# A change to a kernel

A Trainium2 kernel in raw Bass. Each change is traced through the code before it is run; then its result is given, and at the end why.

## The inputs

From the reference program:

~~~python
kernel_name = 'mk_seq_preln_d1_jaxref_r4_1a1d56'
~~~

The reference program's inputs, by name, type and shape:

~~~text
L0_attn_x: float32 [2, 1024, 512]
L0_attn_w_norm: float32 [512]
L0_attn_W_in: float32 [512, 2048]
L0_attn_conv_w: float32 [4, 1024]
L0_attn_conv_b: float32 [1024]
L0_attn_W_xp: float32 [1024, 160]
L0_attn_W_dt: float32 [128, 1024]
L0_attn_b_dt: float32 [1024]
L0_attn_A_log: float32 [1024, 16]
L0_attn_D: float32 [1024]
L0_attn_W_out: float32 [1024, 512]
L0_ffn_norm_w: float32 [512]
L0_ffn_router_w: float32 [32, 512]
L0_ffn_w1: float32 [32, 512, 512]
L0_ffn_w2: float32 [32, 256, 512]
L0_ffn_sg: float32 [512, 512]
L0_ffn_su: float32 [512, 512]
L0_ffn_sd: float32 [512, 512]
~~~

## The kernel

This version passes the check below. Parts that the changes do not touch are left out, as marked.

~~~python
from contextlib import ExitStack
import numpy as np
import concourse.bass as bass
from concourse import mybir
ALU = mybir.AluOpType
ACT = mybir.ActivationFunctionType
AX = mybir.AxisListType
F32 = mybir.dt.float32
F16 = mybir.dt.float16
I32 = mybir.dt.int32
U32 = mybir.dt.uint32
P = 128
NB, LEN, DM = 2, 1024, 512
T = NB * LEN
TT = T // P
DI, NS, DR, KW = 1024, 16, 128, 4
KC = DM // P
DC = DI // P
SEG = 512
# ... lines 20 to 24 left out
E, FI, TOPK = 32, 256, 4
ROW = DM + E
FC = FI // P
SH = 512
NT = T * TOPK // P + E
RING = 4
FREE_FROM = 18048
PASS = 4
EPS_LN, EPS_RMS_A, EPS_RMS_F = 1e-5, 1e-5, 1e-6
EXP_TABLES = "natural_log_exp_and_others"
class Chain:
    def __init__(self, eng, sem, base=0):
        self.eng, self.sem, self.base, self.n = eng, sem, base, 0
    def add(self, ins):
        ins.then_inc(self.sem, 1)
        self.n += 1
    def settle(self):
        self.eng.wait_ge(self.sem, self.base + self.n)
class Memory:
    def __init__(self, nc, offset):
        self.nc, self.free, self.home = nc, offset, {}
    def size(self, shape, dt):
        n = 2 if dt == F16 else 4
        for extent in shape[1:]:
            n *= extent
        return (n + 31) // 32 * 32
    def new(self, name, shape, dt=F32):
        self.home[name] = self.free
        self.free += self.size(shape, dt)
        return self.nc.alloc_sbuf_tensor_at(name, shape, dt, offset=self.home[name])
    def over(self, name, first, shape, dt=F32, skip=0):
        self.home[name] = self.home[first] + skip
        return self.nc.alloc_sbuf_tensor_at(name, shape, dt, offset=self.home[name])
def constants(nc, c, ctx, dram):
    sb = lambda name, shape, dt=F32: ctx.enter_context(nc.sbuf_tensor(name, shape, dt))
    c.ident, c.ones, c.tri = sb("ident", [P, P]), sb("ones", [P, P]), sb("tri", [P, P])
    made = ctx.enter_context(nc.semaphore("const_made"))
    with nc.Block() as block:
        @block.gpsimd
        def _(eng):
            eng.memset(c.ident[:], 0.0).then_inc(made, 1)
            eng.memset(c.ones[:], 1.0).then_inc(made, 1)
            eng.wait_ge(made, 2)
            eng.affine_select(out=c.ident[:], in_=c.ident[:], compare_op=ALU.not_equal, fill=1.0, base=0,
                              pattern=[[-1, P]], channel_multiplier=1).then_inc(made, 1)
            eng.affine_select(out=c.tri[:], in_=c.ones[:], compare_op=ALU.is_gt, fill=0.0, base=0,
                              pattern=[[1, P]], channel_multiplier=-1).then_inc(made, 1)
            eng.wait_ge(made, 4)
def front(nc, c, dram):
    ctx = ExitStack()
    with ctx:
        def sem(name):
            return ctx.enter_context(nc.semaphore(name))
        bank = [ctx.enter_context(nc.psum_tensor(f"bank{i}", [P, SEG], F32)) for i in range(8)]
        da, du_ps, y_ps, work = bank[0:4], bank[4], bank[5], bank[6:8]
        mem = Memory(nc, FREE_FROM)
        new, over = mem.new, mem.over
        h = new("h", [P, NQ, Q, SEG])
        b_rep, c_rep = new("b_rep", [P, NS, SEG]), new("c_rep", [P, NS, SEG])
# ... lines 84 to 102 left out
        c.base = over("base", "h", [P, TT, DM])
        c.norm_f = new("norm_w_f", [P, KC])
        w_r = new("w_router", [P, KC, E])
        w_g, w_u = over("w_sg", "xnT", [P, KC, SH]), over("w_su", "xnT", [P, KC, SH], skip=KC * SH * 4)
        w_d = over("w_sd", "w_in", [P, SH // P, DM])
        flT = over("flat_T", "b_rep", [P, TT, KC, P])
        flat = over("flat_rows", "xa", [P, 2 * ST, DM])
        gs, act = over("gate_silu", "delta", [P, 2, SH]), over("act_shared", "zs", [P, 2, SH])
        actT = over("act_shared_T", "spl", [P, 2, SH // P, P])
        blank = over("blank_row", "w_out", [P, ROW])
        eps_f = new("eps_f", [P, 1])
        f_st6, f_mv = new("f_st6", [P, NSEG, ST, 6]), new("f_mv", [P, NSEG, ST, 2])
        f_lnv, f_rvar, f_ms = new("f_lnv", [P, ST]), new("f_rvar", [P, ST]), new("f_ms", [P, ST])
        f_rstd, f_rrms, f_nmean = new("f_rstd", [P, NSEG, ST]), new("f_rrms", [P, ST]), new("f_nmean", [P, ST])
        f_scale, f_bias = new("f_scale", [P, NSEG, ST]), new("f_bias", [P, NSEG, ST])
# ... lines 118 to 125 stand in the diff
            placed_at[0] += mem.size(shape, dt)
            assert placed_at[0] <= mem.size([P, 2, DC, SEG], F32)
            return tensor
        c.slot_token = inside("slot_token", [P, NT + RING])
        c.tile_ring, c.tile_need = inside("tile_ring", [1, NT], I32), inside("tile_need", [1, NT], I32)
        c.expert_end = inside("expert_end", [1, E], I32)
        c.rows_sent = inside("rows_sent", [1, 1], I32)
        c.tile_wait = inside("tile_wait", [1, NT], I32)
        c.pass_live = inside("pass_live", [1, NT // PASS + 2], I32)
        mx, sm = inside("mx", [P, TT]), inside("sm", [P, TT])
        prob = inside("prob", [P, TT, E])
        top = inside("top", [P, TT, 8])
# ... lines 138 to 145 stand in the diff
        off = inside("off", [P, E])
        NM = T // P
        posn, hit = inside("posn", [P, TT, E]), inside("hit", [P, TT, E])
        cmp = over("cmp", "hit", [P, E, NM])
        lo_i, hi_i = inside("lo_i", [P, TT * TOPK], I32), inside("hi_i", [P, TT * TOPK], I32)
        dest_i = inside("dest_i", [P, TT * TOPK], I32)
        lo, hi = inside("lo", [P, TT * TOPK]), inside("hi", [P, TT * TOPK])
        iota_i, iota = inside("iota_i", [P, P], I32), inside("iota", [P, P])
        tok_i, tok, tok1 = inside("tok_i", [P, TT], I32), inside("tok", [P, TT]), inside("tok1", [P, TT])
        thr_i, thr = inside("thr_i", [P, NM], I32), inside("thr", [P, NM])
        assert T <= 2048
        iota_h = inside("iota_h", [P, P], F16)
        ecmp, etile = inside("ecmp", [P, E]), inside("etile", [P, 1])
        eprev, same = inside("eprev", [P, 1]), inside("same", [P, 1])
        pair_i, pair_f = inside("pair_i", [1, NT], I32), inside("pair_f", [1, NT])
        wait_f = inside("wait_f", [1, NT])
# ... lines 162 to 167 left out
        gu_ps = [(bank[0], bank[1]), (bank[2], bank[3])]
        LISTED = E + 2 * NT
        names = ("const_ready small_loaded aneg_ready diag_ready xp_loaded out_loaded stat_done mv_chain mv_ready ln_chain "
                 "rvar_ready ms_ready rrms_ready scales_ready pool_chain xn_ready tap_done "
                 "conv_chain xs_ready bcd_written sp_chain sp_ready delta_ready "
                 "du_made du_ready bq_made b3_made da_ready scan_done state_saved weighed cmul_done y_summed gate_done "
                 "xr_ready").split()
        S = {n: sem("m_" + n) for n in names}
# ... lines 176 to 181 left out
        xb_loaded = [sem(f"m_xb_loaded{u}") for u in range(2)]
        x1_stored = [sem(f"m_x1_stored{u}") for u in range(2)]
        work_full = [sem(f"m_work_full{u}") for u in range(2)]
# ... lines 185 to 193 stand in the diff
        small = [(norm_w[:], dram.w_norm), (a_neg[:], dram.a_log), (conv_w[:], dram.conv_w),
                 (conv_b[:], dram.conv_b), (b_dt[:], dram.b_dt), (d_skip[:], dram.d_skip),
                 (c.norm_f[:], dram.norm_w), (w_r[:], dram.router_w)]
        shared = [(w_g[:], dram.sg), (w_u[:], dram.su), (w_d[:], dram.sd)]
# ... lines 198 to 245 left out
            gaps[3].insert(0, ("dt", (g + 2) // DC, g + 2, 0))
            return [[it for it in gap if 0 <= it[1] < NSEG] for gap in gaps]
        opening = [("turn", 0, i, 0) for i in range(ST)] + [("in", 0, j, 0) for j in range(DC)]
# ... lines 249 to 267 stand in the diff
        for it in opening + [it for g in range(LAST + 1) for gap in gap_items(g) for it in gap] + closing:
            key = it[:3]
            if it[0] in UNBANKED:
# ... lines 271 to 279 left out
        def filled(eng, kind, s, i):
            u, n = where[kind, s, i]
# ... lines 282 to 286 left out
        def gap_of(g, gap, kind, half=0):
# ... lines 288 to 292 left out
        with nc.Block() as block:
            @block.sync
            def _(eng):
                def load_in(n):
# ... lines 297 to 300 left out
                    eng.dma_start(w_in[:, n % 2], dram.w_in_x[n % DC]).then_inc(in_loaded[n % 2], 16)
                def load_res(g):
# ... lines 303 to 306 left out
                    eng.dma_start(w_res[:, g % 2], dram.w_in_res[g % DC]).then_inc(res_loaded[g % 2], 16)
                def load_dt(g):
# ... lines 309 to 312 left out
                    eng.dma_start(w_dt[:, g % 2], dram.w_dt[g % DC]).then_inc(dt_loaded[g % 2], 16)
                def load_xa(kind, s, i):
# ... lines 315 to 323 left out
                    eng.dma_start(xa[:, n % 2], dram.x[s * ST + i]).then_inc(xa_loaded[n % 2], 16)
                def load_xb(s, i):
                    n = s * ST + i
                    after(eng, x1_stored[n % 2], 16 * (n // 2))
                    eng.dma_start(xb[:, n % 2], dram.x[n]).then_inc(xb_loaded[n % 2], 16)
                def store_x1(s, i):
                    n = s * ST + i
                    read(eng, "out", s, i)
                    eng.dma_start(dram.x1[n], xb[:, n % 2]).then_inc(x1_stored[n % 2], 16)
# ... lines 333 to 359 left out
                for i in range(ST):
                    eng.dma_start(h[:, 0, i, :], dram.x[i]).then_inc(x_loaded[0], 16)
# ... lines 362 to 365 left out
                for i in range(ST):
                    eng.dma_start(h[:, 1, i, :], dram.x[ST + i]).then_inc(x_loaded[1], 16)
                load_xa("turn", 1, 0)
                load_xa("turn", 1, 1)
                eng.dma_start(w_xp[:], dram.w_xp).then_inc(S["xp_loaded"], 16)
# ... lines 371 to 374 left out
                    load_res(g)
                write_bc(0)
                for q in range(NQ):
# ... lines 378 to 386 stand in the diff
                load_dt(2)
                for g in range(LAST + 1):
                    s, d = divmod(g, DC)
# ... lines 390 to 425 left out
                def load_x1(q):
# ... lines 427 to 429 left out
                    eng.dma_start(c.base[:, q * ST:(q + 1) * ST, :], dram.x1_seg[q]).then_inc(f_loaded[q], 16)
                def reload_xb(i):
                    filled(eng, "out", NSEG - 1, i - 2)
                    n = (NSEG - 1) * ST + i
                    eng.dma_start(xb[:, n % 2], dram.x[n]).then_inc(xb_loaded[n % 2], 16)
                def store_flat(g):
                    eng.wait_ge(F["flat_ready"], (g + 1) * ST)
                    a = g % 2 * ST
                    eng.dma_start(dram.flat_seg[g], flat[:, a:a + ST, :]).then_inc(flat_stored[g % 2], 16)
                def load_w1(e):
                    eng.wait_ge(S["cmul_done"], LAST * NQ + e + 1)
                    eng.dma_start(c.w1r[:, e], dram.w1[e]).then_inc(c.w_landed[e], 16)
                def store_base(i):
                    read(eng, "dn", 0, i)
                    eng.dma_start(dram.out[i], c.base[:, i, :]).then_inc(c.base_stored, 16)
# ... lines 445 to 459 left out
                for e in range(RING):
                    eng.dma_start(c.w2r[:, e], dram.w2[e]).then_inc(c.w_landed[e], 16)
                store_flat(3)
# ... lines 463 to 469 stand in the diff
            def _(eng):
                eng.preload_act_table_set(EXP_TABLES)
# ... lines 472 to 479 left out
                def root_mean(s):
                    eng.wait_ge(S["ms_ready"], s + 1)
                    after(eng, S["scales_ready"], s)
# ... lines 483 to 485 left out
                def normed(s, i):
                    if s >= NSEG:
                        return
                    eng.wait_ge(S["scales_ready"], s + 1)
# ... lines 490 to 629 left out
                def last_out(i):
                    ps, taken = filled(eng, "out", NSEG - 1, i)
                    eng.activation(c.base[:, (NSEG - 1) * ST + i, :], ps[:], ACT.Copy).then_inc(taken, 1)
# ... lines 633 to 639 left out
                def flat_root(g):
                    eng.wait_ge(F["ms_ready"], g + 1)
                    after(eng, F["scales_ready"], g)
# ... lines 643 to 645 left out
                def flat_row(t):
                    g, i = divmod(t, ST)
                    eng.wait_ge(F["scales_ready"], g + 1)
                    if g >= 2:
                        eng.wait_ge(flat_stored[g % 2], 16 * (g // 2))
                        filled(eng, "ft", 0, t - 2 * ST)
                    eng.activation(flat[:, t % (2 * ST), :], c.base[:, t, :], ACT.Identity, scale=f_scale[:, g, i:i + 1],
                                   bias=f_bias[:, g, i:i + 1]).then_inc(F["flat_ready"], 1)
                def base_row(t):
                    g, i = divmod(t, ST)
                    eng.wait_ge(F["flat_ready"], t + 1)
# ... lines 657 to 663 stand in the diff
                    ps, taken = filled(eng, "at", 0, i)
                    if i >= 2:
                        filled(eng, "dn", 0, i - 2)
# ... lines 667 to 696 left out
                eng.activation(prob[:], prob[:], ACT.Exp).then_inc(F["exp_done"], 1)
# ... lines 698 to 705 left out
            def _(eng):
# ... lines 707 to 751 left out
                def spread(g, q):
# ... lines 753 to 761 left out
                    eng.tensor_tensor(h[:, q, a:b], du_ps[:].unsqueeze(1).to_broadcast([P, b - a, SEG]),
                                      b_rep[:, Q * q + a:Q * q + b, :], ALU.mult).then_inc(S["bq_made"], 1)
# ... lines 764 to 772 left out
                def gate(g):
                    if g < 0:
                        return
                    s, d = divmod(g, DC)
                    x = xs[:, s % 2, d, :]
                    eng.wait_ge(S["y_summed"], g * NQ + NQ)
                    read(eng, "z", s, g)
                    eng.tensor_tensor(x, y_ps[:], zs[:, g % 2], ALU.mult).then_inc(S["gate_done"], 1)
# ... lines 781 to 808 left out
                def flat_stat(t):
# ... lines 810 to 814 left out
                    eng.bn_stats(f_st6[:, g, i, :], c.base[:, t, :]).then_inc(F["stat"], 1)
# ... lines 816 to 820 left out
                def flat_turned(t):
                    ps, taken = filled(eng, "ft", 0, t)
                    eng.tensor_tensor(flT[:, t], ps[:].rearrange("p (k t) -> p k t", k=KC),
# ... lines 824 to 829 stand in the diff
                def add(i):
                    ps, taken = filled(eng, "dn", 0, i)
                    eng.wait_ge(F["base_made"], i + 1)
                    eng.tensor_tensor(c.base[:, i, :], c.base[:, i, :], ps[:], ALU.add).then_inc(taken, 1)
                ch = Chain(eng, F["chain"])
                row = lambda ap, n: ap.unsqueeze(2).to_broadcast([P, ap.shape[1], n])
                def route_scores():
                    eng.wait_ge(F["logits_done"], 1)
                    logits = logit_ps[:].rearrange("p (t e) -> p t e", t=TT)
# ... lines 839 to 845 stand in the diff
                    ch.add(eng.memset(cum[:, 0, :], 0.0))
                    ch.add(eng.memset(c.slot_token[:, NT:], 0.0))
                    eng.wait_ge(F["exp_done"], 1)
                    ch.add(eng.tensor_reduce(sm[:], prob[:], AX.X, ALU.add))
# ... lines 850 to 852 left out
                    ch.add(eng.tensor_tensor(prob[:], prob[:], row(sm[:], E), ALU.mult))
                    ch.settle()
                    for t in range(TT):
                        ch.add(eng.max(top[:, t, :], prob[:, t, :]))
                    ch.settle()
                def route_ids():
                    for t in range(TT):
                        ch.add(eng.max_index(top_i[:, t, :], top[:, t, :], prob[:, t, :]))
# ... lines 861 to 865 left out
                def route_mask():
                    ex = iota[:, 0:E].unsqueeze(1).to_broadcast([P, TT, E])
                    for k in range(TOPK):
                        ch.add(eng.tensor_tensor(oh[:, k], ex, row(idx[:, :, k], E), ALU.is_equal))
                    ch.settle()
                    ch.add(eng.tensor_tensor(mask[:], oh[:, 0], oh[:, 1], ALU.add))
                    ch.add(eng.tensor_tensor(hit[:], oh[:, 2], oh[:, 3], ALU.add))
                    ch.settle()
                    ch.add(eng.tensor_tensor(mask[:], mask[:], hit[:], ALU.add))
                    for t in range(TT):
                        ch.settle()
                        ch.add(eng.tensor_tensor(cum[:, t + 1, :], cum[:, t, :], mask[:, t, :], ALU.add))
                    ch.settle()
                    eng.memset(hit[:], 0.0).then_inc(F["mask_ready"], 1)
# ... lines 880 to 887 stand in the diff
                    ch.settle()
                    ch.add(eng.tensor_tensor(cmp[:], row(cnt[:], NM), thr[:].unsqueeze(1).to_broadcast([P, E, NM]), ALU.is_gt))
                    ch.settle()
# ... lines 891 to 896 left out
                    ch.add(eng.tensor_tensor(off[:], end[:], nt[:], ALU.subtract))
                    ch.add(eng.tensor_scalar(ecmp[:], end[:], tok[:, 0:1], None, ALU.is_le))
                    ch.settle()
# ... lines 900 to 912 stand in the diff
                    ch.add(eng.tensor_scalar(pair_i[:], pair_i[:], 254, None, ALU.bitwise_and))
                    ch.settle()
                    ch.add(eng.tensor_copy(pair_f[:], pair_i[:]))
                    ch.add(eng.tensor_scalar(off[:], off[:], float(P), None, ALU.mult))
                    ch.settle()
                def route_places():
                    ch.add(eng.tensor_tensor(posn[:], rank_ps[:].rearrange("p (t e) -> p t e", t=TT),
                                             off[:].unsqueeze(1).to_broadcast([P, TT, E]), ALU.add))
# ... lines 921 to 926 left out
                def route_tables():
# ... lines 928 to 941 left out
                    ch.add(eng.scalar_tensor_tensor(wait_f[:], count_ps[0:1, E + NT:E + 2 * NT], -16.0, pair_f[:],
# ... lines 943 to 954 left out
                    ch.add(eng.tensor_scalar(c.rows_sent[:], passes[:], float(16 * PASS // 2), None, ALU.mult))
                    ch.add(eng.tensor_scalar(c.tile_ring[:], c.tile_ring[:], RING - 1, None, ALU.bitwise_and))
                def route_hot(t):
                    if t >= HOT:
                        eng.wait_ge(F["placed"], t - HOT + 1)
                    for k in range(TOPK):
                        n = t * TOPK + k
                        eng.tensor_scalar(oh_lo[:, t % HOT, k], iota_h[:], lo[:, n:n + 1], None, ALU.is_equal)\
                            .then_inc(F["hot_ready"], 1)
                        eng.tensor_scalar(oh_hi[:, t % HOT, k], iota_h[:, 0:NT], hi[:, n:n + 1], tok1[:, t:t + 1],
                                          ALU.is_equal, ALU.mult).then_inc(F["hot_ready"], 1)
# ... lines 966 to 972 stand in the diff
                    for u in range(PASS):
                        eng.tensor_copy(c.which[:, u:u + 1], c.slot_token[:, u:u + 1]).then_inc(F["which_ready"], 1)
                def route(i):
                    if i == 0:
                        route_mask()
                    elif i == 1:
                        route_counts()
                    elif i == 2:
                        route_places()
                    elif i == 3:
                        route_tables()
                    elif i < 8:
# ... lines 985 to 1006 left out
                mult(0)
                route_ids()
# ... lines 1009 to 1014 stand in the diff
            def _(eng):
                eng.memset(eps_ln[:], EPS_LN)
# ... lines 1017 to 1019 left out
                eng.memset(blank[:], 0.0).then_inc(F["blank_made"], 1)
# ... lines 1021 to 1026 left out
                def scales(s):
# ... lines 1028 to 1035 left out
                    eng.tensor_tensor(n_bias[:, s, :], nmean[:], n_scale[:, s, :], ALU.mult).then_inc(S["scales_ready"], 1)
# ... lines 1037 to 1044 left out
                def spread(g, q):
# ... lines 1046 to 1053 left out
                    eng.tensor_tensor(h[:, q, a:b], du[:].unsqueeze(1).to_broadcast([P, b - a, SEG]),
                                      b_rep[:, Q * q + a:Q * q + b, :], ALU.mult).then_inc(S["b3_made"], 1)
# ... lines 1056 to 1094 left out
                def flat_scales(g):
# ... lines 1096 to 1101 left out
                    eng.tensor_tensor(f_bias[:, g, :], f_nmean[:], f_scale[:, g, :], ALU.mult).then_inc(F["scales_ready"], 1)
                for g in range(NSEG):
                    flat_square(g)
                    flat_scales(g)
                filled(eng, "out", NSEG - 1, ST - 1)
# ... lines 1107 to 1112 stand in the diff
                filled(eng, "ft", 0, TT - 1)
                eng.wait_ge(c.weights_stored, 16)
                for u in range(PASS):
                    eng.wait_ge(F["which_ready"], u + 1)
                    eng.wait_ge(c.held_done, u + 1)
                    eng.tensor_tensor(c.held[:], c.ones[:, 0:1], c.ones[:, 0:1], ALU.mult).then_inc(c.held_done, 1)
                    eng.indirect_dma_start(out=c.xg[:, u, :], out_offset=None, in_=dram.flat,
                                           in_offset=bass.IndirectOffsetOnAxis(ap=c.which[:, u:u + 1], axis=0))\
                        .then_inc(c.gathered[u], 16)
            @block.tensor
            def _(eng):
# ... lines 1124 to 1127 left out
                def run(it):
                    kind, s, i, half = it
# ... lines 1130 to 1164 left out
                    elif kind == "out":
                        eng.wait_ge(S["out_loaded"], 16)
                        eng.wait_ge(S["gate_done"], s * DC + (half + 1) * (DC // 2))
                        for d in range(half * DC // 2, (half + 1) * DC // 2):
                            eng.matmul(out[:], xs[:, s % 2, d, i * P:(i + 1) * P], w_out[:, d, :], start=(d == 0), stop=False)
                        if half:
                            n = s * ST + i
                            eng.wait_ge(S["xr_ready"], n + 1)
                            eng.matmul(out[:], c.ident[:], xb[:, n % 2], start=False, stop=True).then_inc(work_full[u], 1)
# ... lines 1174 to 1180 left out
                    elif kind == "dt":
# ... lines 1182 to 1184 left out
                    elif kind == "ft":
                        eng.wait_ge(F["flat_ready"], i + 1)
                        for k in range(KC):
                            ins = eng.transpose(out[:, k * P:(k + 1) * P], flat[:, i % (2 * ST), k * P:(k + 1) * P], c.ident[:])
                        ins.then_inc(work_full[u], 1)
                    elif kind == "lg":
                        eng.wait_ge(S["small_loaded"], NSM)
                        read(eng, "ft", 0, i)
                        for k in range(KC):
                            ins = eng.matmul(logit_ps[:, i * E:(i + 1) * E], flT[:, i, k, :], w_r[:, k, :],
# ... lines 1195 to 1208 stand in the diff
                            ins = eng.transpose(out[:, k * P:(k + 1) * P], act[:, i % 2, k * P:(k + 1) * P], c.ident[:])
                        ins.then_inc(work_full[u], 1)
                    elif kind == "dn":
                        read(eng, "at", 0, i)
# ... lines 1213 to 1215 left out
                    elif kind == "rt" and i == 1:
                        eng.wait_ge(F["mask_ready"], 1)
                        eng.matmul(rank_ps[:], c.tri[:], mask[:].rearrange("p t e -> p (t e)"), start=True, stop=False)
                        eng.matmul(rank_ps[:], c.ones[:], cum[:, 0:TT, :].rearrange("p t e -> p (t e)"), start=False, stop=True)
                        eng.matmul(count_ps[:, 0:E], c.ones[:], cum[:, TT, :], start=True, stop=True).then_inc(F["counted"], 1)
                    elif kind == "rt" and i == 2:
                        eng.wait_ge(F["tiles_ready"], 2)
# ... lines 1223 to 1225 left out
                    elif kind == "rt" and 5 <= i < 5 + TT // HOT:
                        for t in range((i - 5) * HOT, (i - 4) * HOT):
# ... lines 1228 to 1232 left out
                            ins.then_inc(F["placed"], 1)
# ... lines 1234 to 1254 left out
def experts(nc, c, dram):
    ctx = ExitStack()
    with ctx:
        U = PASS
# ... lines 1259 to 1262 left out
        which, held, gathered, xg = c.which, c.held, c.gathered, c.xg
        mem = Memory(nc, c.late)
        sb = mem.new
# ... lines 1266 to 1272 stand in the diff
        y = sb("y", [P, U, DM])
        names = ("which_ready xT_done xT_ready h_done silu_done act_ready aT_done aT_ready y_done y_ready "
                 "expert_ready share_ready sent").split()
        S = {n: ctx.enter_context(nc.semaphore("e_" + n)) for n in names}
# ... lines 1277 to 1279 left out
        def tiles(eng, body):
            with eng.Fori(0, NT // U) as r:
                with eng.If(live(eng, r + 1) > 0):
                    for p in range(0, U, 2):
                        body(r, p)
        with nc.Block() as block:
            @block.sync
            def _(eng):
                for e in range(RING - 1):
                    eng.wait_ge(c.w_landed[e], 32)
                    eng.sem_inc(S["expert_ready"], 1)
                with eng.Fori(0, E // RING - 1) as r:
                    for u in range(RING):
# ... lines 1293 to 1295 left out
                        eng.dma_start(c.w1r[:, u], dram.w1[ds].rearrange("a p k n -> (a p) k n")).then_inc(c.w_landed[u], 16)
                        eng.dma_start(c.w2r[:, u], dram.w2[ds].rearrange("a p k n -> (a p) k n")).then_inc(c.w_landed[u], 16)
                        prev = (u - 1) % RING
                        eng.wait_ge(c.w_landed[prev], r * 32 + (32 if u == 0 else 64))
                        eng.sem_inc(S["expert_ready"], 1)
                eng.wait_ge(c.w_landed[RING - 1], E // RING * 32)
                eng.sem_inc(S["expert_ready"], 1)
            @block.gpsimd
            def _(eng):
                eng.sem_inc(S["sent"], U)
                def gather(r, u):
                    eng.wait_ge(S["xT_done"], r * U + (u + 1))
                    eng.wait_ge(S["which_ready"], r * U + (u + 1))
                    eng.wait_ge(c.held_done, r * U + (u + 1))
                    eng.tensor_tensor(held[:], c.ones[:, 0:1], c.ones[:, 0:1], ALU.mult).then_inc(c.held_done, 1)
                    eng.indirect_dma_start(out=xg[:, u, :], out_offset=None, in_=dram.flat,
                                           in_offset=bass.IndirectOffsetOnAxis(ap=which[:, u:u + 1], axis=0))\
                        .then_inc(gathered[u], 16)
                def scatter(r, u):
                    j = r * U + u
                    eng.wait_ge(S["y_ready"], j + (1 + 2))
                    if not (isinstance(j, int) and j < 2):
                        eng.wait_ge(added[u % 2], r * (8 * U) + u // 2 * 16)
                    if not (isinstance(j, int) and j == 0):
                        eng.wait_ge(added[1 - u % 2],
                                    eng.value_load(c.tile_wait[0:1, bass.ds(j, 1)], min_val=16, max_val=8 * NT))
                    eng.wait_ge(S["sent"], j + U)
# ... lines 1323 to 1352 left out
            def _(eng):
                eng.sem_inc(S["aT_ready"], 2)
                def pair(r, p):
                    for i in (0, 1):
                        j = r * U + (p + i)
                        eng.wait_ge(S["h_done"], j + 1)
                        eng.wait_ge(S["act_ready"], j + 1)
                        eng.activation(gs[:, i], h_ps[i][:, 0:FI], ACT.Silu).then_inc(S["silu_done"], 1)
                    for i in (0, 1):
                        j = r * U + (p + i)
                        eng.wait_ge(S["aT_done"], j + (1 + 2))
                        eng.activation(aT[:, i], aT_ps[i][:, 0:FI].rearrange("p (k t) -> p k t", k=FC), ACT.Copy)\
                            .then_inc(S["aT_ready"], 1)
                tiles(eng, pair)
            @block.vector
# ... lines 1368 to 1374 stand in the diff
                    eng.tensor_tensor(xT[:, i], xT_ps[i][:].rearrange("p (k t) -> p k t", k=KC),
                                      c.norm_f[:].unsqueeze(2).to_broadcast([P, KC, P]), ALU.mult).then_inc(S["xT_ready"], 1)
                def pair(r, p):
                    for i in (0, 1):
                        j = r * U + (p + i)
                        eng.wait_ge(S["silu_done"], j + 1)
                        eng.wait_ge(S["aT_done"], j + 1)
                        eng.tensor_tensor(act[:, i], gs[:, i], h_ps[i][:, FI:2 * FI], ALU.mult).then_inc(S["act_ready"], 1)
                    for i in (0, 1):
                        rows_out(r * U + (p + i + 2), i)
                    for i in (0, 1):
                        j = r * U + (p + i)
                        need = eng.value_load(c.tile_need[0:1, bass.ds(j, 1)], min_val=1, max_val=E)
                        eng.wait_ge(gathered[p + i], r * 16 + 16)
                        eng.tensor_scalar(share[:, p + i:p + i + 1], xg[:, p + i, bass.ds(need + (DM - 1), 1)], 0.0, None,
                                          ALU.add).then_inc(S["share_ready"], 1)
                        eng.tensor_scalar(which[:, p + i:p + i + 1], c.slot_token[:, bass.ds(r * U + (p + i + U), 1)], 0.0, None,
                                          ALU.add).then_inc(S["which_ready"], 1)
                    for i in (0, 1):
                        j = r * U + (p + i)
                        eng.wait_ge(S["y_done"], j + 2)
                        eng.wait_ge(S["share_ready"], j + 1)
                        eng.wait_ge(S["sent"], j + 3)
# ... lines 1398 to 1409 stand in the diff
                    eng.wait_ge(gathered[p + i], pass_ * 16 + 16)
                    eng.wait_ge(S["xT_ready"], j + 1)
                    for k in range(KC):
                        ins = eng.transpose(xT_ps[i][:, k * P:(k + 1) * P], xg[:, p + i, k * P:(k + 1) * P], c.ident[:])
                    ins.then_inc(S["xT_done"], 1)
                def pair(r, p):
                    ring = []
                    for i in (0, 1):
                        j = r * U + (p + i)
                        ring.append(eng.value_load(c.tile_ring[0:1, bass.ds(j, 1)], min_val=0, max_val=RING - 1))
                        need = eng.value_load(c.tile_need[0:1, bass.ds(j, 1)], min_val=1, max_val=E)
                        eng.wait_ge(S["expert_ready"], need)
                        eng.wait_ge(S["xT_ready"], j + (1 + 2))
                        eng.wait_ge(S["act_ready"], j + 1)
# ... lines 1424 to 1427 left out
                    for i in (0, 1):
                        rows_in(r * U + (p + i + 2), (p + 2) % U, i, r + (p + 2) // U)
                    for i in (0, 1):
                        j = r * U + (p + i)
                        eng.wait_ge(S["act_ready"], j + (1 + 2))
                        eng.wait_ge(S["aT_ready"], j + 1)
                        for k in range(FC):
                            ins = eng.transpose(aT_ps[i][:, k * P:(k + 1) * P], act[:, i, k * P:(k + 1) * P], c.ident[:])
                        ins.then_inc(S["aT_done"], 1)
                    for i in (0, 1):
                        j = r * U + (p + i)
                        eng.wait_ge(S["aT_ready"], j + (1 + 2))
                        eng.wait_ge(S["y_ready"], j + 1)
                        for k in range(FC):
# ... lines 1442 to 1449 stand in the diff
        pass
    c = Shared()
    with ExitStack() as ctx:
        constants(nc, c, ctx, dram)
        c.w_landed = [ctx.enter_context(nc.semaphore(f"w_landed{u}")) for u in range(RING)]
        c.gathered = [ctx.enter_context(nc.semaphore(f"e_gathered{u}")) for u in range(PASS)]
        c.held_done = ctx.enter_context(nc.semaphore("e_held"))
        c.base_stored = ctx.enter_context(nc.semaphore("base_stored"))
        c.weights_stored = ctx.enter_context(nc.semaphore("weights_stored"))
        front(nc, c, dram)
        experts(nc, c, dram)
class Dram:
    pass
def tensors(nc, arrays):
    def given(name):
        a = arrays[name]
        return nc.dram_tensor("in_" + name, a.shape, mybir.dt.from_np(a.dtype), kind="ExternalInput").ap()
# ... lines 1467 to 1470 left out
    d.b_dt, d.d_skip, d.a_log = given("b_dt"), given("d_skip"), given("a_log")
    d.w_xp, d.w_dt, d.w_out = given("w_xp"), given("w_dt"), given("w_out")
    d.norm_w, d.router_w = given("norm_w"), given("router_w")
# ... lines 1474 to 1483 stand in the diff
    d.x1_seg = d.x1.rearrange("(s t) p n -> s p t n", t=ST)
    return d
def kernel(**inputs):
    import concourse.bacc as bacc
    from concourse.bass_utils import run_bass_kernel_spmd as run
    g = {k: np.asarray(v) for k, v in inputs.items()}
# ... lines 1490 to 1492 left out
    w_in = a("W_in").reshape(KC, P, 2, DC, P)
    arrays = {
        "x": cont(a("x").reshape(TT, P, DM)),
# ... lines 1496 to 1511 left out
    dram = tensors(nc, arrays)
# ... lines 1513 to 1515 left out
~~~

## The check

Each version is built for the chip and then run in the instruction-level simulator with its race detector on. The run must end, and the outputs must be finite and agree with the reference within bounds. A version can fail by a data race, a semaphore race, a deadlock, NaN or inf, wrong values, a read of memory that it has not written, or a refusal by the build. The simulator fills memory that was never written with NaN and refuses most reads of bytes that still belong to an earlier tile. The race detector takes semaphore waits and drains, with what follows from them, as order. Queue order serves between TensorE's matmuls and transposes, except in the row-tile case below; on another engine it does not order a compute instruction's write after an earlier compute instruction's read, whatever the distance. It also counts as data races, when nothing orders them, two engines on one PSUM bank and 32-partition quadrant, reads included; two matmuls from different row tiles of one tiling mode into one bank and quadrant; and two Pool instructions in which different Q7 cores both read or both write the same 16 partitions, the cores being counted from each operand's start partition. A wait on an engine's compute instruction covers its earlier compute instructions. Most reads of SBUF or PSUM bytes last written under another tensor's name are refused, padding included.

## Change 1, to the kernel above

~~~diff
--- before.py
+++ after.py
@@ -118,8 +118,9 @@
         fr_scale, fr_bias = new("fr_scale", [P, NSEG, ST]), new("fr_bias", [P, NSEG, ST])
         c.w1r, c.w2r = over("w1_ring", "c_rep", [P, RING, KC, 2 * FI]), over("w2_ring", "w_out", [P, RING, FC, DM])
         c.xg = over("xg", "xa", [P, PASS, ROW])
+        c.xT = over("xT", "b_rep", [P, 2, KC, P])
         c.which, c.held = new("which", [P, PASS], I32), new("held", [P, 1])
-        c.late = mem.home["b_rep"]
+        c.late = mem.home["b_rep"] + mem.size([P, 2, KC, P], F32)
         placed_at = [0]
         def inside(name, shape, dt=F32):
             tensor = mem.over(name, "xs", shape, dt, skip=placed_at[0])
@@ -138,8 +139,7 @@
         top_i = inside("top_i", [P, TT, 8], U32)
         idx = inside("idx", [P, TT, TOPK])
         dest = inside("dest", [P, TT, TOPK])
-        wfull = inside("wfull", [P, TT, E])
-        trash, miss = inside("trash", [P, 1]), inside("miss", [P, NT])
+        trash_i, trash, miss = inside("trash_i", [P, NT], I32), inside("trash", [P, NT]), inside("miss", [P, NT])
         oh = inside("oh", [P, TOPK, TT, E])
         mask, cum = inside("mask", [P, TT, E]), inside("cum", [P, TT + 1, E])
         cnt, nt, end, zero = inside("cnt", [P, E]), inside("nt", [P, E]), inside("end", [P, E]), inside("zero", [P, E])
@@ -185,9 +185,9 @@
         work_free = [sem(f"m_work_free{u}") for u in range(2)]
         x_loaded = [sem(f"m_x_loaded{u}") for u in range(2)]
         f_names = ("blank_made blank_stored shared_loaded stat mv_ready ln_chain rvar_ready ms_ready rrms_ready pool_chain "
-                   "scales_ready flat_ready base_made logits_done gu_done silu_done act_ready "
+                   "scales_ready flat_ready base_made logits_done gate_done up_done silu_done act_ready "
                    "iota_made chain max_ready exp_done mask_ready weights_ready counted tiles_ready tiles_turned hot_ready "
-                   "placed which_ready").split()
+                   "placed which_ready xt_done").split()
         F = {n: sem("f_" + n) for n in f_names}
         f_loaded = [sem(f"f_loaded{q}") for q in range(NSEG - 1)]
         flat_stored = [sem(f"f_flat_stored{u}") for u in range(2)]
@@ -249,19 +249,21 @@
         opening += [("bc", 0, 0, 0), ("bc", 0, 0, 1), ("dtr", 0, 0, 0), ("dtr", 0, 0, 1), ("turn", 1, 0, 0)]
         opening += [("dt", 0, 0, 0), ("z", 0, 0, 0), ("dt", 0, 1, 0)]
         HALVED = ("out", "dtr", "bc")
-        UNBANKED = ("lg", "gu", "rt")
+        UNBANKED = ("lg", "gate", "up", "xt", "rt")
         def closing_items():
             last = lambda i, half: ("out", NSEG - 1, i, half)
-            ft, lg, gu = (lambda t: ("ft", 0, t, 0)), (lambda t: ("lg", 0, t, 0)), (lambda i: ("gu", 0, i, 0))
+            ft, lg, xt = (lambda t: ("ft", 0, t, 0)), (lambda t: ("lg", 0, t, 0)), (lambda u: ("xt", 0, u, 0))
+            gate, up = (lambda i: ("gate", 0, i, 0)), (lambda i: ("up", 0, i, 0))
             at, dn, rt = (lambda i: ("at", 0, i, 0)), (lambda i: ("dn", 0, i, 0)), (lambda i: ("rt", 0, i, 0))
             items = [last(0, 0), last(0, 1), last(1, 0), ft(0), last(1, 1), ft(1), last(2, 0), ft(2), lg(0), last(2, 1),
                      ft(3), lg(1), last(3, 0), ft(4), lg(2), ft(5), last(3, 1), ft(6), lg(3), ft(7)]
             for t in range(4, 8):
                 items += [lg(t), ft(t + 4)]
             items += [lg(t) for t in range(8, 12)]
-            items += [gu(0), ft(12), ft(13), lg(12), ft(14), lg(13), ft(15), lg(14), lg(15)]
+            items += [gate(0), up(0), ft(12), ft(13), lg(12), ft(14), lg(13), ft(15), lg(14), lg(15)]
             for i in range(TT):
-                items += ([gu(i + 1)] if i + 1 < TT else []) + [at(i), dn(i), rt(i)]
+                items += [gate(i + 1), at(i), up(i + 1)] if i + 1 < TT else [at(i), xt(0), xt(1)]
+                items += [dn(i), rt(i)]
             return items
         closing = closing_items()
         where, uses, held, turn = {}, [0, 0], None, 0
@@ -378,9 +380,10 @@
                     load_b(0, q)
                     load_c(0, q)
                 eng.wait_ge(F["blank_made"], 1)
-                eng.dma_start(dram.flat[T:T + P, :], blank[:]).then_inc(F["blank_stored"], 16)
-                eng.dma_start(dram.out[TT], blank[:, 0:DM]).then_inc(F["blank_stored"], 16)
-                eng.wait_ge(F["blank_stored"], 32)
+                for n in range(2):
+                    eng.dma_start(dram.flat[T + n * P:T + (n + 1) * P, :], blank[:]).then_inc(F["blank_stored"], 16)
+                    eng.dma_start(dram.out[TT + n], blank[:, 0:DM]).then_inc(F["blank_stored"], 16)
+                eng.wait_ge(F["blank_stored"], 64)
                 eng.dma_start(w_out[:], dram.w_out).then_inc(S["out_loaded"], 16)
                 load_in(DC)
                 load_in(DC + 1)
@@ -463,7 +466,7 @@
                 for i in range(3):
                     store_base(i)
                 eng.wait_ge(F["weights_ready"], 1)
-                eng.dma_start(dram.flat_w, wfull[:]).then_inc(c.weights_stored, 16)
+                eng.dma_start(dram.flat_w, prob[:]).then_inc(c.weights_stored, 16)
                 for i in range(3, TT):
                     store_base(i)
             @block.scalar
@@ -657,7 +660,7 @@
                     x = c.base[:, t, :]
                     eng.activation(x, x, ACT.Identity, scale=fr_scale[:, g, i:i + 1], bias=fr_bias[:, g, i:i + 1])                        .then_inc(F["base_made"], 1)
                 def silu_gate(i):
-                    eng.wait_ge(F["gu_done"], i + 1)
+                    eng.wait_ge(F["gate_done"], i + 1)
                     after(eng, F["act_ready"], i - 1)
                     eng.activation(gs[:, i % 2], gu_ps[i % 2][0][:], ACT.Silu).then_inc(F["silu_done"], 1)
                 def act_turned(i):
@@ -824,6 +827,7 @@
                                       c.norm_f[:].unsqueeze(2).to_broadcast([P, KC, P]), ALU.mult).then_inc(taken, 1)
                 def mult(i):
                     eng.wait_ge(F["silu_done"], i + 1)
+                    eng.wait_ge(F["up_done"], i + 1)
                     if i >= 2:
                         filled(eng, "at", 0, i - 2)
                     eng.tensor_tensor(act[:, i % 2], gs[:, i % 2], gu_ps[i % 2][1][:], ALU.mult).then_inc(F["act_ready"], 1)
@@ -839,7 +843,7 @@
                     ch.add(eng.tensor_reduce(mx[:], logits, AX.X, ALU.max))
                     ch.settle()
                     eng.tensor_tensor(prob[:], logits, row(mx[:], E), ALU.subtract).then_inc(F["max_ready"], 1)
-                    eng.wait_ge(F["iota_made"], 3)
+                    eng.wait_ge(F["iota_made"], 4)
                     for a, b in ((iota, iota_i), (iota_h, iota_i), (tok, tok_i), (thr, thr_i)):
                         ch.add(eng.tensor_copy(a[:], b[:]))
                     ch.add(eng.memset(zero[:], 0.0))
@@ -880,8 +884,8 @@
                 def route_counts():
                     ch.add(eng.tensor_tensor(prob[:], prob[:], row(sm[:], E), ALU.mult))
                     ch.settle()
-                    eng.tensor_tensor(wfull[:], prob[:], mask[:], ALU.mult).then_inc(F["weights_ready"], 1)
-                    ch.add(eng.tensor_scalar(trash[:], tok[:, 0:1], float(T + 1), None, ALU.add))
+                    eng.tensor_tensor(prob[:], prob[:], mask[:], ALU.mult).then_inc(F["weights_ready"], 1)
+                    ch.add(eng.tensor_copy(trash[:], trash_i[:]))
                     ch.add(eng.tensor_scalar(tok1[:], tok[:], 1.0, None, ALU.add))
                     eng.wait_ge(F["counted"], 1)
                     ch.add(eng.tensor_copy(cnt[:], count_ps[:, 0:E]))
@@ -900,13 +904,13 @@
                     ch.add(eng.tensor_reduce(etile[:], ecmp[:], AX.X, ALU.add))
                     ch.settle()
                     ch.add(eng.tensor_scalar(ecmp[:], end[:], tok[:, 0:1], None, ALU.is_lt))
-                    ch.add(eng.tensor_scalar(same[:], etile[:], float(E), None, ALU.is_lt))
+                    ch.add(eng.tensor_scalar(same[:], etile[:], float(E), None, ALU.is_ge))
                     ch.settle()
                     ch.add(eng.tensor_reduce(eprev[:], ecmp[:], AX.X, ALU.add))
                     ch.settle()
                     ch.add(eng.tensor_tensor(eprev[:], eprev[:], etile[:], ALU.is_equal))
                     ch.settle()
-                    eng.tensor_tensor(same[:], same[:], eprev[:], ALU.mult).then_inc(F["tiles_ready"], 1)
+                    eng.tensor_tensor(same[:], same[:], eprev[:], ALU.max).then_inc(F["tiles_ready"], 1)
                     eng.tensor_scalar(etile[:], etile[:], float(E - 1), None, ALU.min).then_inc(F["tiles_ready"], 1)
                     ch.add(eng.tensor_scalar(pair_i[:], iota_i[0:1, 0:NT], 1, None, ALU.add))
                     ch.settle()
@@ -966,7 +970,7 @@
                 def route_list():
                     eng.wait_ge(F["placed"], TT)
                     slots = count_ps[:, LISTED:LISTED + NT]
-                    ch.add(eng.tensor_scalar(miss[:], slots, 0.0, trash[:], ALU.is_equal, ALU.mult))
+                    ch.add(eng.scalar_tensor_tensor(miss[:], slots, 0.0, trash[:], ALU.is_equal, ALU.mult))
                     ch.settle()
                     ch.add(eng.scalar_tensor_tensor(c.slot_token[:, 0:NT], slots, -1.0, miss[:], ALU.add, ALU.add))
                     ch.settle()
@@ -1009,6 +1013,11 @@
                 for i in range(TT):
                     if i + 1 < TT:
                         mult(i + 1)
+                    if i == TT - 1:
+                        for u in (0, 1):
+                            eng.wait_ge(F["xt_done"], u + 1)
+                            eng.tensor_tensor(c.xT[:, u], gu_ps[0][u][:].rearrange("p (k t) -> p k t", k=KC),
+                                              c.norm_f[:].unsqueeze(2).to_broadcast([P, KC, P]), ALU.mult)
                     add(i)
                     route(i)
             @block.gpsimd
@@ -1107,6 +1116,7 @@
                 eng.iota(iota_i[:], pattern=[[1, P]], base=0, channel_multiplier=0).then_inc(F["iota_made"], 1)
                 eng.iota(tok_i[:], pattern=[[P, TT]], base=0, channel_multiplier=1).then_inc(F["iota_made"], 1)
                 eng.iota(thr_i[:], pattern=[[P, NM]], base=0, channel_multiplier=0).then_inc(F["iota_made"], 1)
+                eng.iota(trash_i[:], pattern=[[0, NT // 2], [P, 2]], base=T + 1, channel_multiplier=1).then_inc(F["iota_made"], 1)
                 eng.sem_inc(c.held_done, 1)
                 for u in range(2):
                     eng.wait_ge(flat_stored[u], 32)
@@ -1195,14 +1205,20 @@
                                              start=(k == 0), stop=(k == KC - 1))
                         if i == TT - 1:
                             ins.then_inc(F["logits_done"], 1)
-                    elif kind == "gu":
+                    elif kind in ("gate", "up"):
                         eng.wait_ge(F["shared_loaded"], 16 * len(shared))
                         read(eng, "ft", 0, i)
                         after(eng, F["act_ready"], i - 1)
-                        for w, to in ((w_g, gu_ps[i % 2][0]), (w_u, gu_ps[i % 2][1])):
-                            for k in range(KC):
-                                ins = eng.matmul(to[:], flT[:, i, k, :], w[:, k, :], start=(k == 0), stop=(k == KC - 1))
-                        ins.then_inc(F["gu_done"], 1)
+                        w, to, made = {"gate": (w_g, gu_ps[i % 2][0], "gate_done"), "up": (w_u, gu_ps[i % 2][1], "up_done")}[kind]
+                        for k in range(KC):
+                            ins = eng.matmul(to[:], flT[:, i, k, :], w[:, k, :], start=(k == 0), stop=(k == KC - 1))
+                        ins.then_inc(F[made], 1)
+                    elif kind == "xt":
+                        eng.wait_ge(c.gathered[i], 16)
+                        eng.wait_ge(F["act_ready"], TT - 1)
+                        for k in range(KC):
+                            ins = eng.transpose(gu_ps[0][i][:, k * P:(k + 1) * P], c.xg[:, i, k * P:(k + 1) * P], c.ident[:])
+                        ins.then_inc(F["xt_done"], 1)
                     elif kind == "at":
                         eng.wait_ge(F["act_ready"], i + 1)
                         for k in range(SH // P):
@@ -1266,7 +1282,7 @@
         into = sb("into", [P, U], I32)
         share = sb("share", [P, U])
         sent = sb("sent", [P, 1])
-        xT = sb("xT", [P, 2, KC, P])
+        xT = c.xT
         gs = sb("gs", [P, 2, FI])
         act = sb("act", [P, 2, FI])
         aT = sb("aT", [P, 2, FC, P])
@@ -1368,7 +1384,7 @@
             def _(eng):
                 eng.sem_inc(S["act_ready"], 2)
                 eng.sem_inc(S["y_ready"], 2)
-                eng.sem_inc(S["xT_ready"], 2)
+                eng.sem_inc(S["xT_ready"], 2 + 2)
                 eng.sem_inc(S["which_ready"], U)
                 def rows_out(j, i):
                     eng.wait_ge(S["xT_done"], j + (1 + U))
@@ -1398,12 +1414,10 @@
                         eng.tensor_scalar(into[:, p + i:p + i + 1], c.slot_token[:, bass.ds(j, 1)], 0.0, None, ALU.add)
                         eng.tensor_scalar(y[:, p + i, :], y_ps[i][:], share[:, p + i:p + i + 1], None, ALU.mult)\
                             .then_inc(S["y_ready"], 1)
-                for i in (0, 1):
-                    rows_out(i, i)
                 tiles(eng, pair)
             @block.tensor
             def _(eng):
-                eng.sem_inc(S["xT_done"], U)
+                eng.sem_inc(S["xT_done"], U + 2)
                 eng.sem_inc(S["aT_done"], 2)
                 eng.sem_inc(S["y_done"], 1)
                 def rows_in(j, p, i, pass_):
@@ -1442,8 +1456,6 @@
                             ins = eng.matmul(y_ps[i][:], aT[:, i, k, :], c.w2r[:, bass.ds(ring[i], 1), k, :].rearrange("p a n -> p (a n)"),
                                              start=(k == 0), stop=(k == FC - 1))
                         ins.then_inc(S["y_done"], 1)
-                for i in (0, 1):
-                    rows_in(i, 0, i, 0)
                 tiles(eng, pair)
 def build(nc, dram):
     class Shared:
@@ -1474,10 +1486,10 @@
     d.sg, d.su, d.sd = given("sg"), given("su"), given("sd")
     d.w1, d.w2 = given("w1"), given("w2")
     d.bcd = nc.dram_tensor("bcd", (NB * HALVES, 2 * NS, SEG), F32, kind="Internal").ap()
-    d.out = nc.dram_tensor("out", (TT + 1, P, DM), F32, kind="ExternalOutput").ap()
+    d.out = nc.dram_tensor("out", (TT + 2, P, DM), F32, kind="ExternalOutput").ap()
     d.out_rows = d.out.rearrange("t p n -> (t p) n")
     d.x1 = nc.dram_tensor("x1", (TT, P, DM), F32, kind="Internal").ap()
-    d.flat = nc.dram_tensor("flat", (T + P, ROW), F32, kind="Internal").ap()
+    d.flat = nc.dram_tensor("flat", (T + 2 * P, ROW), F32, kind="Internal").ap()
     d.flat_seg = d.flat[0:T, 0:DM].rearrange("(s t p) n -> s p t n", t=ST, p=P)
     d.flat_w = d.flat[0:T, DM:ROW].rearrange("(t p) e -> p t e", p=P)
     d.x_seg = d.x.rearrange("(s t) p n -> s p t n", t=ST)
~~~

### Trace

1. Hunks in order.
- `c.xT` laid over `b_rep`, 4,096 bytes; `c.late` moves up 4,096.
- `wfull` goes; `trash_i` [P, NT] I32 is added and `trash` widens to [P, NT].
- `gu_done` splits into `gate_done`/`up_done`; `xt_done` is added.
- The closing list has `gate(i+1), at(i), up(i+1)`, with `xt(0), xt(1)` after `at(15)`.
- Two blank blocks are stored to `flat` and `out`; the wait becomes 64.
- `flat_w` is stored from `prob`.
- `silu_gate` waits `gate_done`; `mult` also waits `up_done`.
- `iota_made` wait becomes 4.
- `prob` is masked in place; `trash` is copied from `trash_i`.
- `same` becomes (etile >= E) max (eprev == etile).
- `miss` uses a two-tensor form.
- Vector writes `c.xT` at i = 15; Pool gains an iota; PE gains `xt`.
- `experts` takes `c.xT`, seeds `xT_ready` 4 and `xT_done` 6, and drops the opening `rows_in`/`rows_out`.
- `out` and `flat` each gain 128 rows.

2. Bytes of `xT`. `flT` starts at `b_rep` and each tile takes KC*P*4 = 2,048 bytes, so `xT` covers `flT[:, 0:2]`. Could a reader of these still run? They are read by `lg`, `gate` and `up` of items 0 and 1 on PE. Vector writes `xT` after `xt_done`, incremented by a much later PE instruction, and a wait covers the earlier ones. The experts' private tensors start after it, so no new overlap arises: 4,096 bytes left the experts' list and `late` moved by the same amount. The name is unique, because `experts` reuses the handle.

3. Gate/up split. `gate(i)` and `up(i)` both call `after(act_ready, i - 1)`, so mult(i-2), last reader of that pair of banks, is done. While scalar reads `gu_ps[i%2][0]`, PE may write `gu_ps[i%2][1]`, a different bank. `mult` reads bank [1] after `up_done` i+1. For i = 1, PE runs gate(1), at(0), up(1); at(0) needs act_ready 1, which needs gate(0), up(0), silu(0), all issued before. Vector's mult(1) needs up(1), which needs only at(0) ahead of it, then add(0) follows dn(0). A middle trip, i = 8: mult(9) also waits at(7), earlier on PE. No cycle.

4. Is `xt` a deadlock? PE waits `gathered[i]` 16, before dn(15). The gather needs `which_ready` 1 and 2 from `route_list`, `weights_stored`, `flat_stored` 32 and ft(15). `route_list` waits `placed` 16, raised by PE items rt(5) up to 4+TT//HOT. Vector reaches the `xt_done` wait at i = 15, after route(14). The line that calls `route_list`, and HOT, are left out. A call at or before i = 14 leaves no cycle, and nothing printed puts it at 15: the branch `elif i < 8` covers four hot steps, so the list would follow soon after. `weights_stored` follows weights_ready from route(1), after three base stores; no tie to dn(15).

5. PSUM for `xt`. `act_ready` >= 15 means mult(14) is complete, and its silu before it; item 15 uses the odd pair. PE writes bank 0 then bank 1; Vector reads bank 0 only after `xt_done` 1 and bank 1 after 2. Later PE work goes to work or routing banks. The left-out lines place `logit_ps`, `rank_ps` and `count_ps`; the gate/up banks already ran beside them.

6. The `xT` write has no increment. Who orders it before the experts' matmul? Next on Vector is `add(15)`, which increments `taken`; sync's `store_base(15)` waits on that through `read(eng, "dn", 0, i)`. That completion covers the earlier `xT` writes, and sync then joins the end of the block before PE enters the next one. Ordered.

7. Experts' counts. `xT_done` = U + tiles turned, now 6 at entry. rows_out(2) waits 2+5 = 7, met by PE's turn of tile 2. gather for pass 1, slot 0 waits 5: tile 0 was turned in front. The share read of `xg[:, 0]` is held by `which_ready` 5, issued after it on Vector. `xT_ready` seed 4: pair 0 waits 3 and 4, met; rows_in(2) waits 3, met, and no earlier tile used its `xT_ps` in this block; rows_in(4) waits 5, which is rows_out(2). rows_out(2) overwrites `xT[:, 0]` after tile 2's turn, issued behind tile 0's h matmuls. The dropped `gathered` wait for slots 0 and 1 is now in `xt`, while Vector keeps its own before `share`.

8. Masking in place. `prob` is settled before the multiply; the DMA waits `weights_ready`, and no printed line writes `prob` afterwards. Earlier `max_index` reads precede the already present first multiply and sit behind chain settles. The space inside `xs` shrinks: 2,048 bytes go, 384 + 352 come.

9. Trash rows. The iota pattern gives column n = 2a+b the value 2049 + 128b + p. An empty slot becomes 2048 + 128b + p, at most 2303; `flat` has 2304 rows and `out` 18*128 = 2304. Both added blocks are filled with zeros. Four DMAs give 64, matching the wait before `w_out` overlays `blank`. Pool writes `trash_i` after the last "out" item, when `xs` is done; Vector waits 4 increments. `miss` has one PSUM input, and the float copy is exact.

10. Does the looser `same` race? `same` appears to take 16 off `tile_wait`, letting tile j overlap j-1. For padding tiles all rows are trash; j and j-1 have opposite parity, hence disjoint trash blocks, even where j-1 is a partial real tile. Same parity is fully waited: r*32 + u//2*16 counts all 2r + u//2 earlier scatters; j = 5 gives 32, tiles 1 and 3. So each `added` semaphore has one scatter in flight and a lower threshold cannot be met by mixed increments. For j = 1 the value could fall to 0 against `min_val=16`; the clamp would be in lines left out, and same-expert tiles 0 and 1 already posed that case.

11. Host slicing of `out` is left out; a slice by TT or T is unaffected by a second extra block.

12. Weighing. No fault follows from the printed lines. The riskiest new access is PE's read of `c.xT` in the experts' block, closed by `store_base(15)` waiting on `add(15)` before the block ends. Remaining doubt is in the hidden `route_list` call index and the wait clamp. The forecast is a pass.

Verdict before the run: it passes the check (chance of passing: 81 in 100).

### Result

The version passed the check. It also gave the right result on a Trainium2 chip.

## Why change 1 passed

A near version failed with a data race:

~~~text
RaceCondition: Single-core race (core 0)
READ(out) without proper synchronization with prior op WRITE(out) that updates e_added0 to 640, but this READ only waited on e_added0 >= 624. Both are SDMA packets (numbered per (queue, engine) ring, over the whole run, in the order their producers registered them): prior is packet #160 on SWDGE queue 0 (qPoolDynamic) engine 0; current is packet #161 on SWDGE queue 0 (qPoolDynamic) engine 0: same ring (engine 0), but no packet from #160 up to (not including) #161 carries DMB, and a bit on the later packet itself orders nothing before it. Remedy: DMB on the earlier packet (or one between them)  [cut]
[cut]
~~~

From that version to this one (the hunks that bear on the fault; one other is left out):

~~~diff
--- before.py
+++ after.py
@@ -140,6 +140,5 @@
         idx = inside("idx", [P, TT, TOPK])
         dest = inside("dest", [P, TT, TOPK])
-        wfull = inside("wfull", [P, TT, E])
-        trash, miss = inside("trash", [P, 1]), inside("miss", [P, NT])
+        trash_i, trash, miss = inside("trash_i", [P, NT], I32), inside("trash", [P, NT]), inside("miss", [P, NT])
         oh = inside("oh", [P, TOPK, TT, E])
         mask, cum = inside("mask", [P, TT, E]), inside("cum", [P, TT + 1, E])
@@ -382,7 +381,8 @@
                     load_c(0, q)
                 eng.wait_ge(F["blank_made"], 1)
-                eng.dma_start(dram.flat[T:T + P, :], blank[:]).then_inc(F["blank_stored"], 16)
-                eng.dma_start(dram.out[TT], blank[:, 0:DM]).then_inc(F["blank_stored"], 16)
-                eng.wait_ge(F["blank_stored"], 32)
+                for n in range(2):
+                    eng.dma_start(dram.flat[T + n * P:T + (n + 1) * P, :], blank[:]).then_inc(F["blank_stored"], 16)
+                    eng.dma_start(dram.out[TT + n], blank[:, 0:DM]).then_inc(F["blank_stored"], 16)
+                eng.wait_ge(F["blank_stored"], 64)
                 eng.dma_start(w_out[:], dram.w_out).then_inc(S["out_loaded"], 16)
                 load_in(DC)
@@ -844,5 +844,5 @@
                     ch.settle()
                     eng.tensor_tensor(prob[:], logits, row(mx[:], E), ALU.subtract).then_inc(F["max_ready"], 1)
-                    eng.wait_ge(F["iota_made"], 3)
+                    eng.wait_ge(F["iota_made"], 4)
                     for a, b in ((iota, iota_i), (iota_h, iota_i), (tok, tok_i), (thr, thr_i)):
                         ch.add(eng.tensor_copy(a[:], b[:]))
@@ -885,6 +885,6 @@
                     ch.add(eng.tensor_tensor(prob[:], prob[:], row(sm[:], E), ALU.mult))
                     ch.settle()
-                    eng.tensor_tensor(wfull[:], prob[:], mask[:], ALU.mult).then_inc(F["weights_ready"], 1)
-                    ch.add(eng.tensor_scalar(trash[:], tok[:, 0:1], float(T + 1), None, ALU.add))
+                    eng.tensor_tensor(prob[:], prob[:], mask[:], ALU.mult).then_inc(F["weights_ready"], 1)
+                    ch.add(eng.tensor_copy(trash[:], trash_i[:]))
                     ch.add(eng.tensor_scalar(tok1[:], tok[:], 1.0, None, ALU.add))
                     eng.wait_ge(F["counted"], 1)
@@ -971,5 +971,5 @@
                     eng.wait_ge(F["placed"], TT)
                     slots = count_ps[:, LISTED:LISTED + NT]
-                    ch.add(eng.tensor_scalar(miss[:], slots, 0.0, trash[:], ALU.is_equal, ALU.mult))
+                    ch.add(eng.scalar_tensor_tensor(miss[:], slots, 0.0, trash[:], ALU.is_equal, ALU.mult))
                     ch.settle()
                     ch.add(eng.scalar_tensor_tensor(c.slot_token[:, 0:NT], slots, -1.0, miss[:], ALU.add, ALU.add))
@@ -1117,4 +1117,5 @@
                 eng.iota(tok_i[:], pattern=[[P, TT]], base=0, channel_multiplier=1).then_inc(F["iota_made"], 1)
                 eng.iota(thr_i[:], pattern=[[P, NM]], base=0, channel_multiplier=0).then_inc(F["iota_made"], 1)
+                eng.iota(trash_i[:], pattern=[[0, NT // 2], [P, 2]], base=T + 1, channel_multiplier=1).then_inc(F["iota_made"], 1)
                 eng.sem_inc(c.held_done, 1)
                 for u in range(2):
@@ -1486,8 +1487,8 @@
     d.w1, d.w2 = given("w1"), given("w2")
     d.bcd = nc.dram_tensor("bcd", (NB * HALVES, 2 * NS, SEG), F32, kind="Internal").ap()
-    d.out = nc.dram_tensor("out", (TT + 1, P, DM), F32, kind="ExternalOutput").ap()
+    d.out = nc.dram_tensor("out", (TT + 2, P, DM), F32, kind="ExternalOutput").ap()
     d.out_rows = d.out.rearrange("t p n -> (t p) n")
     d.x1 = nc.dram_tensor("x1", (TT, P, DM), F32, kind="Internal").ap()
-    d.flat = nc.dram_tensor("flat", (T + P, ROW), F32, kind="Internal").ap()
+    d.flat = nc.dram_tensor("flat", (T + 2 * P, ROW), F32, kind="Internal").ap()
     d.flat_seg = d.flat[0:T, 0:DM].rearrange("(s t p) n -> s p t n", t=ST, p=P)
     d.flat_w = d.flat[0:T, DM:ROW].rearrange("(t p) e -> p t e", p=P)
~~~

The most exposed place is the relaxed ordering of scatters. `same` is now also set where `etile` is at least E, so a padding tile waits for one scatter fewer on the other parity's semaphore.

The near version already had that. The later scatter in the message waited `e_added0` >= 624, while the earlier one raises it to 640, a gap of exactly one scatter. An odd tile j = 79 fits: (79 + 1) & 254 = 80, times 8 is 640, less 16 is 624. The message names neither tile; likely tile 79 is padding and tile 78 a partial real tile. Their empty slots then aimed at the same rows, because `trash` was one value per partition, `tok[:, 0:1]` plus `float(T + 1)`.

Here `pattern=[[0, NT // 2], [P, 2]], base=T + 1` gives even tiles rows 2048 to 2175 and odd tiles 2176 to 2303. `out` has (16 + 2) * 128 = 2304 rows, and both extra blocks are zeroed in `out` and `flat`. Same-parity tiles stay ordered by `r * (8 * U) + u // 2 * 16`.

The rule comes from the message and from the Trainium skill's DMA page: sharing a ring does not order two DMAs, and an accumulate overlapping another access of the same bytes needs a semaphore wait. Disjoint rows remove the need. On a chip the near race would likely touch only trash rows; not run.

The trace in hindsight. The forecast was right. Step 10 decided it: it asked whether the looser `same` races and closed it by opposite parity and disjoint blocks; step 9 supplied the rows, at most 2303 of 2304. Step 12 ranked the read of `c.xT` as riskiest, while the near run shows the scatter rows were the sensitive place. Steps 4, 6, 10 and 11 rested on left-out lines: the call of `route_list`, the body of `read`, the clamp behind `min_val=16`, and the host slice. The pass settles for the inputs run that no deadlock or out-of-bounds wait value arises there.

To carry over. When a wait between accumulating scatters is lowered, check every pair of tiles it now lets overlap for shared destination rows, dummy rows of padding slots included.
